# Last routed-attention batch: transposed probabilities spread over two PSUM banks and two evacuating engines, with an earlier scatter

A Trainium2 kernel in raw Bass, reviewed for correctness before it was run.

## The reference

~~~python
import numpy as np
import jax
import jax.numpy as jnp
def _softmax(x, axis=-1):
    return jax.nn.softmax(x, axis=axis)
def _gelu(x):
    return jax.nn.gelu(x, approximate=True)
def _silu(x):
    return jax.nn.silu(x)
def _sigmoid(x):
    return jax.nn.sigmoid(x)
def _layernorm(x, axis=-1, eps=1e-05):
    m = jnp.mean(x, axis=axis, keepdims=True)
    v = jnp.var(x, axis=axis, keepdims=True)
    return (x - m) / jnp.sqrt(v + eps)
def _scatter_add(tgt, idx, src, axis=0):
    return tgt.at[idx].add(src)
def _segment_sum(src, seg, n):
    return jax.ops.segment_sum(src, seg, n)
kernel_name = 'mk_adaln_d1_jaxref_r8_296332'
def setup_inputs(seed: int=0):
    np.random.seed(seed)
    _w = jnp.asarray
    def _L0_attn_setup():
        import jax, jax.numpy as jnp
        import numpy as np
        import math
        DK = 128
        key = jax.random.key(seed)
        k1, k2 = jax.random.split(key)
        x = jax.random.normal(k1, (4, 256, 128), dtype=jnp.float32)
        W = jax.random.normal(k2, (128, 3 * DK), dtype=jnp.float32) * (1.0 / math.sqrt(128))
        b = jnp.zeros((3 * DK,), dtype=jnp.float32)
        return {'x': x, 'W': W, 'b': b}
    _L0_attn_in = _L0_attn_setup()
    def _L0_ffn_setup():
        import jax, jax.numpy as jnp
        import numpy as np
        B, N, D = (4, 1024, 128)
        HEADS, DH = (8, 64)
        HID = HEADS * DH
        WIN = 128
        NQ, NKV = (128, 256)
        EPS, N_ITERS, FETCH_K = (1.0, 50, 9.0 / 8.0)
        SCALE = DH ** (-0.5)
        def rmsnorm(x, gamma):
            norm = jnp.maximum(jnp.linalg.norm(x, axis=-1, keepdims=True), 1e-12)
            return x / norm * x.shape[-1] ** 0.5 * gamma
        def coor_descent(s, k):
            logk = jnp.log(jnp.asarray(k, s.dtype))
            def body(_, ab):
                a, b = ab
                a = EPS * (logk - jax.nn.logsumexp((s + b) / EPS, axis=-1, keepdims=True))
                b = -jax.nn.relu(s + a)
                return (a, b)
            a, b = jax.lax.fori_loop(0, N_ITERS, body, (jnp.zeros_like(s[..., :1]), -s))
            return jnp.exp((s + a + b) / EPS)
        def route(x, routing_token, num_tokens):
            s = jnp.einsum('bnd,d->bn', x, routing_token)
            k = min(num_tokens * FETCH_K, x.shape[1])
            scores = coor_descent(s, k)
            sel_scores, sel_idx = jax.lax.top_k(scores, num_tokens)
            sel_scores = sel_scores + jax.lax.stop_gradient(1.0 - sel_scores)
            return (sel_scores, sel_idx)
        def light_local_attn(x, gamma, wq, wkv, wo):
            b, n, d = x.shape
            xn = rmsnorm(x, gamma)
            q = xn @ wq
            k, v = jnp.split(xn @ wkv, 2, axis=-1)
            def win(t):
                return t.reshape(b, n // WIN, WIN, HEADS, DH).transpose(0, 1, 3, 2, 4)
            q, k, v = (win(q) * SCALE, win(k), win(v))
            attn = jax.nn.softmax(jnp.einsum('bwhid,bwhjd->bwhij', q, k), axis=-1)
            out = jnp.einsum('bwhij,bwhjd->bwhid', attn, v)
            out = out.transpose(0, 1, 3, 2, 4).reshape(b, n, HID)
            return out @ wo
        def heavy_attn(xq, context, scores_kv, gamma, wq, wkv_t, wo):
            b, nq, d = xq.shape
            nkv = context.shape[1]
            xqn = rmsnorm(xq, gamma)
            ctx = rmsnorm(context, gamma)[:, None]
            q = (xqn @ wq).reshape(b, nq, HEADS, DH).transpose(0, 2, 1, 3) * SCALE
            kvw = wkv_t.reshape(1, HEADS, 2 * DH, d)
            kv = jnp.einsum('rhdi,brni->brhnd', kvw, ctx)
            k, v = jnp.split(kv, 2, axis=-1)
            v = v * scores_kv[:, None, None, :, None]
            k = k.reshape(b, HEADS, nkv, DH)
            v = v.reshape(b, HEADS, nkv, DH)
            attn = jax.nn.softmax(jnp.einsum('bhid,bhjd->bhij', q, k), axis=-1)
            out = jnp.einsum('bhij,bhjd->bhid', attn, v)
            out = out.transpose(0, 2, 1, 3).reshape(b, nq, HID)
            return out @ wo
        key = jax.random.key(seed)
        ks = jax.random.split(key, 10)
        lin = lambda k, shape, fan: jax.random.normal(k, shape, jnp.float32) * fan ** (-0.5)
        return dict(x=jax.random.normal(ks[0], (B, N, D), jnp.float32), gamma_light=jnp.ones((D,), jnp.float32), wq_light=lin(ks[1], (D, HID), D), wkv_light=lin(ks[2], (D, 2 * HID), D), wo_light=lin(ks[3], (HID, D), HID), q_routing_token=jax.random.normal(ks[4], (D,), jnp.float32), kv_routing_token=jax.random.normal(ks[5], (D,), jnp.float32), gamma_heavy=jnp.ones((D,), jnp.float32), wq_heavy=lin(ks[6], (D, HID), D), wkv_heavy=lin(ks[7], (2 * HID, D), D), wo_heavy=lin(ks[8], (HID, D), HID))
    _L0_ffn_in = _L0_ffn_setup()
    _L0_c = _w((lambda *s: np.random.randn(*s).astype(np.float32) * 0.05)(16, 128))
    _L0_wmod = _w((lambda *s: np.random.randn(*s).astype(np.float32) * 0.05)(128, 6 * 128) * 128 ** (-0.5))
    _d = {'L0_attn_x': _L0_attn_in['x'], 'L0_attn_W': _L0_attn_in['W'], 'L0_attn_b': _L0_attn_in['b'], 'L0_ffn_gamma_light': _L0_ffn_in['gamma_light'], 'L0_ffn_wq_light': _L0_ffn_in['wq_light'], 'L0_ffn_wkv_light': _L0_ffn_in['wkv_light'], 'L0_ffn_wo_light': _L0_ffn_in['wo_light'], 'L0_ffn_q_routing_token': _L0_ffn_in['q_routing_token'], 'L0_ffn_kv_routing_token': _L0_ffn_in['kv_routing_token'], 'L0_ffn_gamma_heavy': _L0_ffn_in['gamma_heavy'], 'L0_ffn_wq_heavy': _L0_ffn_in['wq_heavy'], 'L0_ffn_wkv_heavy': _L0_ffn_in['wkv_heavy'], 'L0_ffn_wo_heavy': _L0_ffn_in['wo_heavy'], 'L0_c': _L0_c, 'L0_wmod': _L0_wmod}
    _x0 = _d['L0_attn_x']
    _d['L0_attn_x'] = jax.random.normal(jax.random.fold_in(jax.random.key(seed), 1), (16, 256, 128), dtype=_x0.dtype)
    del _x0
    return _d
def reference(L0_attn_x, L0_attn_W, L0_attn_b, L0_ffn_gamma_light, L0_ffn_wq_light, L0_ffn_wkv_light, L0_ffn_wo_light, L0_ffn_q_routing_token, L0_ffn_kv_routing_token, L0_ffn_gamma_heavy, L0_ffn_wq_heavy, L0_ffn_wkv_heavy, L0_ffn_wo_heavy, L0_c, L0_wmod):
    def _L0_attn_ref(x, W, b):
        import jax, jax.numpy as jnp
        import numpy as np
        import math
        DK = 128
        qkv = jnp.einsum('btc,cd->btd', x, W) + b
        q, k, v = jnp.split(qkv, 3, axis=-1)
        scale = 1.0 / math.sqrt(DK)
        weights = jnp.einsum('btc,bTc->btT', q, k) * scale
        T = weights.shape[-1]
        mask = jnp.tril(jnp.ones((T, T), dtype=jnp.float32))
        logits = jnp.where(mask == 0, jnp.float32(-9000000000000000.0), weights)
        attention = jax.nn.softmax(logits, axis=-1)
        values = jnp.einsum('btT,bTc->btc', attention, v)
        return values
    def _L0_ffn_ref(x, gamma_light, wq_light, wkv_light, wo_light, q_routing_token, kv_routing_token, gamma_heavy, wq_heavy, wkv_heavy, wo_heavy):
        import jax, jax.numpy as jnp
        import numpy as np
        B, N, D = (4, 1024, 128)
        HEADS, DH = (8, 64)
        HID = HEADS * DH
        WIN = 128
        NQ, NKV = (128, 256)
        EPS, N_ITERS, FETCH_K = (1.0, 50, 9.0 / 8.0)
        SCALE = DH ** (-0.5)
        def rmsnorm(x, gamma):
            norm = jnp.maximum(jnp.linalg.norm(x, axis=-1, keepdims=True), 1e-12)
            return x / norm * x.shape[-1] ** 0.5 * gamma
        def coor_descent(s, k):
            logk = jnp.log(jnp.asarray(k, s.dtype))
            def body(_, ab):
                a, b = ab
                a = EPS * (logk - jax.nn.logsumexp((s + b) / EPS, axis=-1, keepdims=True))
                b = -jax.nn.relu(s + a)
                return (a, b)
            a, b = jax.lax.fori_loop(0, N_ITERS, body, (jnp.zeros_like(s[..., :1]), -s))
            return jnp.exp((s + a + b) / EPS)
        def route(x, routing_token, num_tokens):
            s = jnp.einsum('bnd,d->bn', x, routing_token)
            k = min(num_tokens * FETCH_K, x.shape[1])
            scores = coor_descent(s, k)
            sel_scores, sel_idx = jax.lax.top_k(scores, num_tokens)
            sel_scores = sel_scores + jax.lax.stop_gradient(1.0 - sel_scores)
            return (sel_scores, sel_idx)
        def light_local_attn(x, gamma, wq, wkv, wo):
            b, n, d = x.shape
            xn = rmsnorm(x, gamma)
            q = xn @ wq
            k, v = jnp.split(xn @ wkv, 2, axis=-1)
            def win(t):
                return t.reshape(b, n // WIN, WIN, HEADS, DH).transpose(0, 1, 3, 2, 4)
            q, k, v = (win(q) * SCALE, win(k), win(v))
            attn = jax.nn.softmax(jnp.einsum('bwhid,bwhjd->bwhij', q, k), axis=-1)
            out = jnp.einsum('bwhij,bwhjd->bwhid', attn, v)
            out = out.transpose(0, 1, 3, 2, 4).reshape(b, n, HID)
            return out @ wo
        def heavy_attn(xq, context, scores_kv, gamma, wq, wkv_t, wo):
            b, nq, d = xq.shape
            nkv = context.shape[1]
            xqn = rmsnorm(xq, gamma)
            ctx = rmsnorm(context, gamma)[:, None]
            q = (xqn @ wq).reshape(b, nq, HEADS, DH).transpose(0, 2, 1, 3) * SCALE
            kvw = wkv_t.reshape(1, HEADS, 2 * DH, d)
            kv = jnp.einsum('rhdi,brni->brhnd', kvw, ctx)
            k, v = jnp.split(kv, 2, axis=-1)
            v = v * scores_kv[:, None, None, :, None]
            k = k.reshape(b, HEADS, nkv, DH)
            v = v.reshape(b, HEADS, nkv, DH)
            attn = jax.nn.softmax(jnp.einsum('bhid,bhjd->bhij', q, k), axis=-1)
            out = jnp.einsum('bhij,bhjd->bhid', attn, v)
            out = out.transpose(0, 2, 1, 3).reshape(b, nq, HID)
            return out @ wo
        b = x.shape[0]
        light_out = light_local_attn(x, gamma_light, wq_light, wkv_light, wo_light)
        scores_q, idx_q = route(x, q_routing_token, NQ)
        scores_kv, idx_kv = route(x, kv_routing_token, NKV)
        routed_q = jnp.take_along_axis(x, idx_q[..., None], axis=1)
        routed_kv = jnp.take_along_axis(x, idx_kv[..., None], axis=1)
        routed_out = heavy_attn(routed_q, routed_kv, scores_kv, gamma_heavy, wq_heavy, wkv_heavy, wo_heavy)
        routed_out = routed_out * scores_q[..., None]
        heavy_out = jnp.zeros_like(x).at[jnp.arange(b)[:, None], idx_q].set(routed_out)
        return light_out + heavy_out
    x = L0_attn_x
    mod = (_silu(L0_c) @ L0_wmod).reshape(L0_c.shape[0], 6, 1, -1)
    sa, ca, ga, sb, cb, gb = (mod[:, 0], mod[:, 1], mod[:, 2], mod[:, 3], mod[:, 4], mod[:, 5])
    ga = (2 * (ga >= 0) - 1) * jnp.maximum(jnp.abs(ga), 0.25)
    gb = (2 * (gb >= 0) - 1) * jnp.maximum(jnp.abs(gb), 0.25)
    h = _layernorm(x, axis=-1) * (1 + ca) + sa
    x = x + ga * _L0_attn_ref(h, L0_attn_W, L0_attn_b)
    h = _layernorm(x, axis=-1) * (1 + cb) + sb
    x = x + gb * _L0_ffn_ref(h, L0_ffn_gamma_light, L0_ffn_wq_light, L0_ffn_wkv_light, L0_ffn_wo_light, L0_ffn_q_routing_token, L0_ffn_kv_routing_token, L0_ffn_gamma_heavy, L0_ffn_wq_heavy, L0_ffn_wkv_heavy, L0_ffn_wo_heavy)
    return x
_drawn_inputs = setup_inputs
def setup_inputs(seed=0):
    import zlib
    import numpy as np
    out = dict(_drawn_inputs(seed))
    spreads = {'L0_attn_b': (0.0, 0.307),
     'L0_ffn_gamma_light': (1.0, 0.6),
     'L0_ffn_gamma_heavy': (1.0, 0.6)}
    factors = {'L0_ffn_q_routing_token': 2.956, 'L0_ffn_kv_routing_token': 8.0}
    for name, (base, spread) in spreads.items():
        noise = np.random.default_rng([zlib.crc32(name.encode()), seed]).standard_normal(out[name].shape)
        drawn = base * np.exp(spread * noise) if base else spread * noise
        out[name] = jnp.asarray(drawn.astype(out[name].dtype))
    for name, factor in factors.items():
        out[name] = (out[name] * factor).astype(out[name].dtype)
    return out
~~~

## The kernel before

This version passed the check below.

Parts that the change does not touch are left out, as marked.

~~~python
from contextlib import ExitStack
import numpy as np
import concourse.bass as bass
from concourse import mybir
from concourse.alu_op_type import AluOpType as ALU
ACT = mybir.ActivationFunctionType
AX = mybir.AxisListType
F32 = mybir.dt.float32
F32R = mybir.dt.float32r
U32 = mybir.dt.uint32
P = 128
B, N, D = 16, 256, 128
C = N // P
HEADS, DH = 8, 64
HID = HEADS * DH
NQ = 128
K_Q, K_KV = NQ * 9 / 8, float(N)
CD_ITERS = 50
LN_EPS = 1e-5
MASKED = -9.0e15
ATTN_SCALE = float(D) ** -0.5
HEAD_SCALE = float(DH) ** -0.5
PAIRS = B // 2
# ... lines 24 to 27 left out
A_AT = [5 * b // 2 for b in range(B)]
SCORES_AT = A_AT[-1] + 12
H0 = SCORES_AT + 29
L0 = H0 - 4 * B
END = H0 + 4 * B + 16
def run_slots(stages):
    for t in range(END):
        for phase, lag, f, *unit in stages:
# ... lines 36 to 44 left out
def adaln_routed_attention(nc, x, w_attn, b_attn, gamma_l, wq_l, wkv_l, wo_l, q_tok, kv_tok,
                           gamma_h, wq_h, wkv_h, wo_h, c, wmod, out):
    with ExitStack() as ctx:
        def sb(name, shape, dt=F32):
            return ctx.enter_context(nc.sbuf_tensor(name, shape, dt))
        def sem(name):
            return ctx.enter_context(nc.semaphore(name))
        ps = [ctx.enter_context(nc.psum_tensor(f"bank{i}", [P, 512], F32)) for i in range(8)]
        xh_dram = nc.dram_tensor("xh_scratch", [B * N, D], F32).ap()
        mod_rows_dram = nc.dram_tensor("mod_rows_scratch", [B, 4, D], F32).ap()
        out_rows = out.rearrange("b n d -> (b n) d")
        X = sb("X", [P, B, C, D])
# ... lines 57 to 82 left out
        R = 2 * B
# ... lines 84 to 120 left out
        QT = [sb(f"QT{i}", [P, 4, N]) for i in two]
        KT = [sb(f"KT{i}", [P, 4, N]) for i in two]
        V = [sb(f"V{i}", [P, C, HID]) for i in two]
# ... lines 124 to 129 left out
        sb = lambda name, shape, dt=F32: early.enter_context(nc.sbuf_tensor(name, shape, dt))
# ... lines 131 to 147 left out
        sb = late
        pr = [sb(f"pr{i}", [P, 512]) for i in range(4)]
        pt = [sb(f"pt{i}", [P, 512]) for i in range(4)]
        oT = [sb(f"oT{i}", [P, 4, P]) for i in two]
        s_rows = sb("s_rows", [R, N])
        smax = sb("smax", [R, 1])
# ... lines 154 to 166 left out
        xg = [sb(f"xg{i}", [NQ, D]) for i in two]
        xq = [sb(f"xq{i}", [P, NQ]) for i in two]
        rt = [sb(f"rt{i}", [NQ, D]) for i in two]
        x_in = [sem(f"x_in{i}") for i in range(4)]
# ... lines 171 to 173 left out
        mod_in = [sem(f"mod_in{i}") for i in range(2)]
        g_const, g_tab = sem("g_const"), sem("g_tab")
        st1_done, mv1_sums, mv1_parts, ve1_done, rs1_done, nm1_done = (
            sem("st1_done"), sem("mv1_sums"), sem("mv1_parts"), sem("ve1_done"), sem("rs1_done"), sem("nm1_done"))
        c_exp, c_den, c_act, cT_ps, cT_sb = sem("c_exp"), sem("c_den"), sem("c_act"), sem("cT_ps"), sem("cT_sb")
        col_ps, row_ps, col_sb, row_sb, gate_done, fix_done = (
            sem("col_ps"), sem("row_ps"), sem("col_sb"), sem("row_sb"), sem("gate_done"), sem("fix_done"))
        w_small, w_ps, w_scaled, w_hi, w_split = (
            sem("w_small"), sem("w_ps"), sem("w_scaled"), sem("w_hi"), sem("w_split"))
        a = {n: sem("a_" + n) for n in (
            "xl", "hp", "hT", "qkp", "vp", "qkT", "v", "Sp", "sm", "nmx", "p", "PTp", "PT", "Op", "ri",
            "ao", "x1", "st", "mv", "ve", "rs", "nm", "hn", "hm", "h2", "ss", "ssc", "rn", "s4", "S", "xh",
            "xhd0", "xhd1", "xp", "xhi", "xlo")}
        r = {n: sem("r_" + n) for n in (
            "Sd", "Sp", "rows", "smax", "c", "t", "e", "u", "ln", "na", "sc", "top", "at", "left", "w1", "w", "t1", "selp",
            "selT")}
        lt = {n: sem("l_" + n) for n in (
            "qkp", "vp", "qka", "qkd", "va", "vd", "Sp", "mx", "p", "ri", "pn", "PTp", "PT", "Op", "oTa", "oTd", "outp",
            "fin", "x", "st")}
        hv = {n: sem("h_" + n) for n in (
            "xg0", "xg1", "xqp", "xq", "qp", "q", "kp", "ka", "kd", "vp", "v", "Sp", "mx", "p", "ri", "pn",
            "PTp", "PT", "Op", "oT", "outp", "fin", "out0", "out1")}
        block = ctx.enter_context(nc.Block())
        MOD_FIRST = 4
        ROUNDS = NQ // 8
        HEAVY_PIECES = (4, 6)
        ACT_PT = SCORES_AT - L0 - 6
        SCORE_BANKS = ((0, 7), (2, 3))
        VALUE_BANKS = (6, 4)
        U_FIRST = float(np.float32(np.exp(40.0)))
        SEGMENTS = (0, 17, 33, CD_ITERS - 1)
        ITERATIONS_AT = {SCORES_AT + at: (n, n + count) for at, n, count in (
            (3, 0, 6), (4, 6, 6), (5, 12, 5), (8, 17, 6), (9, 23, 6), (10, 29, 4), (13, 33, 6), (14, 39, 6), (15, 45, 4))}
        LN_AT = [SCORES_AT + at for at in (6, 11, 16)]
        TOP_AT = SCORES_AT + 18
        PACK_AT = TOP_AT + ROUNDS // 2
        A_LAGS = {"s": 4, "x": 13, "h": 2, "qk": 3, "o": 7, "p": 5, "v": 4}
        A_BANKS = {"x": 5, "h": 5, "s": 1, "o": 1, "p": 5, "qk": 1, "v": 5}
        FILL_BANKS = {"x": 6, "h": 5, "s": 2, "o": 3, "p": 4, "qk": 1, "v": 5}
        def a_bank(use, b):
            return (FILL_BANKS if A_AT[b] + A_LAGS[use] < L0 else A_BANKS)[use]
        def evacuation(use, b):
            name, per_batch = {"x": ("xlo", 1), "h": ("hT", 1), "p": ("PT", 1), "v": ("v", 1),
                               "s": ("sm", 2), "o": ("ao", 2), "qk": ("qkT", 2)}[use]
            return a[name], per_batch * (b + 1)
        def emptied(use, b):
            order = sorted((A_AT[i] + lag, n, u, i) for i in range(B) for n, (u, lag) in enumerate(A_LAGS.items())
                           if a_bank(u, i) == a_bank(use, b))
            n = [(u, i) for _, _, u, i in order].index((use, b))
            return evacuation(*order[n - 1][2:]) if n else (None, 0)
        def filled(use):
            last = [b for b in range(B) if A_AT[b] + A_LAGS[use] < L0]
            return evacuation(use, last[-1]) if last else (None, 0)
        @block.sync
        def _(sp):
# ... lines 229 to 248 left out
            def store_light(b):
                sp.wait_ge(lt["x"], b + 1)
                sp.dma_start(out[b].rearrange("(c p) d -> p c d", p=P), X[:, b]).then_inc(lt["st"], 16)
            run_slots([("A", 13, keep_rows), ("L", 12, store_light)])
            sp.wait_ge(lt["st"], 16 * B)
            for k in range(2):
                sp.wait_ge(hv[f"out{k}"], 16 * PAIRS)
        @block.gpsimd
        def _(pool):
            pool.memset(ident[:, :], 0.0).then_inc(g_const, 1)
            pool.memset(mask[:, :], 0.0).then_inc(g_const, 1)
            pool.memset(neg_half[:, :], -0.5).then_inc(g_const, 1)
# ... lines 261 to 265 left out
            pool.wait_ge(g_const, 7)
            pool.affine_select(ident[:, :], ident[:, :], pattern=[[-1, P]], compare_op=ALU.not_equal, fill=1.0,
                               base=0, channel_multiplier=1).then_inc(g_tab, 1)
            pool.affine_select(mask[:, 0:P], mask[:, 0:P], pattern=[[-1, P]], compare_op=ALU.is_ge, fill=MASKED,
# ... lines 270 to 311 left out
            def xhat(b):
# ... lines 313 to 316 left out
                pool.tensor_tensor(xhs[k][:, :, :], h2[k][:, :, :], rn[k][:, :, None].broadcast_to([P, C, D]), ALU.mult)\
                    .then_inc(a["xh"], 1)
            def normalise(b, u):
                g = 4 * b + u
                pool.wait_ge(lt["ri"], g + 1)
                q = pr[u][:, :].rearrange("p (h t) -> p h t", h=4)
                pool.tensor_tensor(q, q, rinv[u][:, :, None].broadcast_to([P, 4, P]), ALU.mult)\
                    .then_inc(lt["pn"], 1)
            def add_light(b):
                pool.wait_ge(lt["fin"], b + 1)
                pool.tensor_tensor(X[:, b], X[:, b], tmp[b % 2][:, :, :], ALU.add).then_inc(lt["x"], 1)
            def normalise_h(b, u):
                g = 4 * b + u
                pool.wait_ge(hv["ri"], g + 1)
                q = pr[u][:, :].rearrange("p (h t) -> p h t", h=2)
                pool.tensor_tensor(q, q, rinv[u][:, 0:2, None].broadcast_to([P, 2, N]), ALU.mult)\
                    .then_inc(hv["pn"], 1)
            def gather_rows(b):
                at_least(pool, hv["xqp"], b - 1)
                pool.indirect_dma_start(xg[b % 2][:, :], None, xh_dram, bass.IndirectOffsetOnAxis(rows_at[:, b:b + 1], 0))\
                    .then_inc(hv[f"xg{b % 2}"], 16)
            def gather_first(t):
                if t == H0 - 1:
                    pool.wait_ge(r["selT"], 1)
                    for i in range(2):
                        pool.wait_ge(a[f"xhd{i}"], 8 * B)
                    gather_rows(0)
            def gather(b):
                if b + 1 < B:
                    gather_rows(b + 1)
            def scatter(b):
                pool.wait_ge(hv["fin"], b + 1)
                if b == 0:
                    pool.wait_ge(lt["st"], 16 * B)
                pool.indirect_dma_start(out_rows, bass.IndirectOffsetOnAxis(rows_at[:, b:b + 1], 0), rt[b % 2][:, :], None,
                                        compute_op=ALU.add).then_inc(hv[f"out{b % 2}"], 16)
            run_slots([("L", 5, normalise, 1), ("A", 12, xhat), ("L", 13, add_light), ("A", 8, ln2_rstd),
                       ("T", 0, gather_first), ("H", 9, normalise_h, 3), ("L", 4, normalise, 0), ("A", 11, rms),
                       ("A", 7, residual), ("H", 6, normalise_h, 0), ("H", 6, normalise_h, 1), ("H", 6, normalise_h, 2),
                       ("H", 1, gather), ("L", 6, normalise, 3), ("H", 19, scatter), ("L", 5, normalise, 2),
                       ("A", 9, modulate)])
        @block.scalar
        def _(act):
            act.preload_act_table_set("natural_log_exp_and_others")
            act.dma_start(c_sb[:, :], c).then_inc(c_in, 16)
            act.dma_start(wmod_sb[:, :], wmod).then_inc(wmod_in, 16)
            for j in range(2):
                act.dma_start(b_col[:, j:j + 1], b_attn[j * D:(j + 1) * D].rearrange("(p a) -> p a", a=1)).then_inc(col_in, 16)
            act.wait_ge(c_in, 16)
            act.activation(c_e[:, :], c_sb[:, :], ACT.Exp, scale=-1.0).then_inc(c_exp, 1)
            act.dma_start(gam_col[:, 0:1], gamma_l.rearrange("(p a) -> p a", a=1)).then_inc(gam_in, 16)
            act.dma_start(gam_col[:, 1:2], gamma_h.rearrange("(p a) -> p a", a=1)).then_inc(gam_in, 16)
            act.wait_ge(col_sb, 2)
            rs1_bc = rs1[:, :].rearrange("p (b c) -> p b c", c=C)
            nm1_bc = nm1[:, :].rearrange("p (b c) -> p b c", c=C)
            def ln1(b):
                k = b % 2
                act.wait_ge(nm1_done, 1 if b < 4 else 2)
                at_least(act, a["hp"], b - 1)
                for i in range(C):
                    act.activation(xl[k][:, i, :], X[:, b, i, :], ACT.Identity, bias=nm1_bc[:, b, i:i + 1],
# ... lines 378 to 400 left out
            def exps_a(b):
                k = b % 2
                act.wait_ge(a["nmx"], b + 1)
                at_least(act, a["PTp"], b - 1)
                at_least(act, a["ri"], b - 1)
                act.activation(sm[k][:, 0:P], sm[k][:, 0:P], ACT.Exp, bias=nmxa[k][:, 0:1],
# ... lines 407 to 409 left out
            def pt_evac_a(b):
                act.wait_ge(a["PTp"], b + 1)
                at_least(act, a["Op"], b - 1)
                act.activation(pta[b % 2][:, :], ps[a_bank("p", b)][:, 0:3 * P], ACT.Copy).then_inc(a["PT"], 1)
            def squares(b):
                k = b % 2
# ... lines 416 to 436 left out
            def project_evac(b, j):
                act.wait_ge(lt["qkp"], 4 * b + 2 * j + 1)
                at_least(act, lt["Sp"], 2 * (b - 1))
                act.activation((QT, KT)[j][b % 2][:, 0:2, :], ps[0][:, :].rearrange("p (c t) -> p c t", c=2), ACT.Copy)\
                    .then_inc(lt["qka"], 1)
            def q_evac_l(b):
                project_evac(b, 0)
            def k_evac_l(b):
                project_evac(b, 1)
            def v_evac_l(b):
                act.wait_ge(lt["vp"], 2 * b + 1)
                at_least(act, lt["Op"], 2 * (b - 2) + 1)
                act.activation(V[b % 2][:, 0, :], ps[0][:, :], ACT.Copy).then_inc(lt["va"], 1)
            def o_evac(b):
                act.wait_ge(lt["Op"], 2 * b + 1)
                at_least(act, lt["outp"], b)
                act.activation(oT[0][:, :, :], ps[6][:, :].rearrange("p (q t) -> p q t", q=4), ACT.Copy)\
                    .then_inc(lt["oTa"], 1)
            def exps(b, u):
                g = 4 * b + u
                act.wait_ge(lt["mx"], g + 1)
                at_least(act, lt["PTp"], g - 3)
                bank = SCORE_BANKS[u // 2][u % 2]
                for i in range(4):
                    act.activation(pr[u][:, i * P:(i + 1) * P], ps[bank][:, i * P:(i + 1) * P], ACT.Exp,
                                   bias=nmx[u][:, i:i + 1],
                                   accum_out=sums[u][:, i:i + 1]).then_inc(lt["p"], 1)
            def pt_evac_act(b, u):
                g = 4 * b + u
                if g < ACT_PT:
                    return
                act.wait_ge(lt["PTp"], g + 1)
                at_least(act, lt["Op"], g // 2 - 1)
                act.wait_ge(lt["PT"], g)
                act.activation(pt[u][:, :], ps[4][:, :], ACT.Copy).then_inc(lt["PT"], 1)
            def xq_evac(b):
                act.wait_ge(hv["xqp"], b + 1)
                act.activation(xq[b % 2][:, :], ps[1][:, 0:NQ], ACT.Copy).then_inc(hv["xq"], 1)
            def k_evac_h(b):
                act.wait_ge(hv["kp"], 2 * b + 1)
                if b < 2:
# ... lines 478 to 480 left out
                    .then_inc(hv["ka"], 1)
            def q_evac_h(b):
                act.wait_ge(hv["qp"], b + 1)
                if b < 2:
                    act.wait_ge(lt["Sp"], 2 * (B - 1 + b))
                at_least(act, hv["Sp"], 2 * (b - 1))
                act.activation(QT[b % 2][:, :, 0:NQ], ps[0][:, :].rearrange("p (c t) -> p c t", c=4), ACT.Copy)\
                    .then_inc(hv["q"], 1)
            def exps_h(b, u):
                g = 4 * b + u
                act.wait_ge(hv["mx"], g + 1)
                if g < 4:
                    act.wait_ge(lt["PTp"], 4 * B - 3 + g)
                at_least(act, hv["PTp"], g - 3)
                bank = SCORE_BANKS[u // 2][u % 2]
                for i in range(2):
                    act.activation(pr[u][:, i * N:(i + 1) * N], ps[bank][:, i * N:(i + 1) * N], ACT.Exp,
                                   bias=nmx[u][:, i:i + 1],
                                   accum_out=sums[u][:, i:i + 1]).then_inc(hv["p"], 1)
            def pt_evac_h(b, u):
                g = 4 * b + u
                act.wait_ge(hv["PTp"], g + 1)
                if g == 0:
                    act.wait_ge(lt["Op"], 2 * B)
                at_least(act, hv["Op"], b)
                act.activation(pt[u][:, :], ps[4][:, :], ACT.Copy).then_inc(hv["PT"], 1)
            run_slots([("A", 6, pt_evac_a), ("H", 8, pt_evac_h, 3), ("H", 3, k_evac_h), ("L", 7, pt_evac_act, 2),
                       ("A", 5, exps_a), ("T", 0, cd_act), ("H", 6, exps_h, 3), ("L", 6, pt_evac_act, 1),
                       ("A", 2, h_evac), ("L", 5, exps, 2), ("L", 3, k_evac_l), ("H", 5, exps_h, 1), ("L", 2, q_evac_l),
                       ("L", 4, exps, 0), ("H", 6, pt_evac_h, 0), ("A", 13, xt_hi), ("H", 5, exps_h, 2),
                       ("A", 3, qk_evac), ("H", 1, xq_evac), ("L", 7, pt_evac_act, 3), ("L", 4, exps, 1),
                       ("L", 6, exps, 3), ("A", 10, squares), ("L", 5, pt_evac_act, 0), ("A", 1, ln1),
                       ("H", 2, q_evac_h), ("L", 9, o_evac), ("H", 7, pt_evac_h, 2), ("H", 4, exps_h, 0), ("A", 9, ln2),
                       ("H", 6, pt_evac_h, 1), ("L", 4, v_evac_l)])
        @block.tensor
        def _(pe):
            def triple(out, weights, moving, start=True, stop=True):
                pe.matmul(out, weights[1], moving[0], start=start, stop=False)
                pe.matmul(out, weights[0], moving[1], start=False, stop=False)
                return pe.matmul(out, weights[0], moving[0], start=False, stop=stop)
            pe.wait_ge(g_tab, 1)
            pe.wait_ge(c_act, 1)
            pe.transpose(ps[4][:, 0:B], c_s[:, :], ident[0:B, 0:B]).then_inc(cT_ps, 1)
            pe.wait_ge(cT_sb, 1)
            pe.wait_ge(wmod_in, 16)
# ... lines 526 to 531 left out
            def heavy_piece(t):
                if t not in HEAVY_PIECES:
                    return
                n = HEAVY_PIECES.index(t)
                if n == 0:
                    pe.wait_ge(col_sb, 2)
                    pe.wait_ge(wh_in, 80)
                else:
                    pe.wait_ge(w_split, 4)
                for q in range(4):
                    mm = pe.transpose(ps[7][:, q * P:(q + 1) * P], (wk_hT, wv_hT)[n][:, q, :], ident[:, :])
                mm.then_inc(w_ps, 1)
            def h_transpose(b):
                pe.wait_ge(a["xl"], 2 * b + 2)
                at_least(pe, *emptied("h", b))
                for i in range(C):
                    mm = pe.transpose(ps[a_bank("h", b)][:, i * P:(i + 1) * P], xl[b % 2][:, i, :], ident[:, :])
                mm.then_inc(a["hp"], 1)
            def query_key(b):
# ... lines 551 to 566 left out
            def p_transpose_a(b):
                pe.wait_ge(a["p"], 2 * b + 2)
                at_least(pe, *emptied("p", b))
                for i in range(3):
                    mm = pe.transpose(ps[a_bank("p", b)][:, i * P:(i + 1) * P], sm[b % 2][:, i * P:(i + 1) * P], ident[:, :])
                mm.then_inc(a["PTp"], 1)
            def values_a(b):
                k = b % 2
                pe.wait_ge(a["PT"], b + 1)
                pe.wait_ge(a["v"], b + 1)
                at_least(pe, *emptied("o", b))
                pe.matmul(ps[a_bank("o", b)][:, 0:P], pta[k][:, 0:P], va[k][:, 0, :], start=True, stop=True)
                pe.matmul(ps[a_bank("o", b)][:, P:2 * P], pta[k][:, P:2 * P], va[k][:, 0, :], start=True, stop=False)
                pe.matmul(ps[a_bank("o", b)][:, P:2 * P], pta[k][:, 2 * P:3 * P], va[k][:, 1, :], start=False, stop=True)\
                    .then_inc(a["Op"], 1)
            def x_transpose(b):
                pe.wait_ge(a["xh"], b + 1)
# ... lines 584 to 589 left out
            def selection(t):
# ... lines 591 to 596 left out
                if t == PACK_AT:
# ... lines 598 to 600 left out
                    mm.then_inc(r["selp"], 1)
            def project_half(bank, weights, half, b):
                for i in range(2):
                    c = 2 * half + i
# ... lines 605 to 641 left out
            def p_transpose(b, u):
# ... lines 643 to 648 left out
                else:
                    pe.wait_ge(lt["PT"], g)
                for i in range(4):
                    mm = pe.transpose(ps[4][:, i * P:(i + 1) * P], pr[u][:, i * P:(i + 1) * P], ident[:, :])
                mm.then_inc(lt["PTp"], 1)
            def values(b):
                if b == 0:
# ... lines 656 to 659 left out
                for w in range(C):
                    pe.wait_ge(lt["PT"], 4 * b + 2 * w + 2)
                    if w == 1:
                        pe.wait_ge(lt["vd"], b + 1)
                    for q in range(4):
                        for i in range(2):
                            h = 2 * q + i
                            mm = pe.matmul(ps[VALUE_BANKS[w]][i * DH:(i + 1) * DH, q * P:(q + 1) * P],
                                           V[b % 2][:, w, h * DH:(h + 1) * DH],
                                           pt[2 * w + i][:, q * P:(q + 1) * P], start=True, stop=True)
                    mm.then_inc(lt["Op"], 1)
            def out_light(b):
                if b == 0:
                    pe.wait_ge(wo_in, 32)
                for w in range(C):
                    pe.wait_ge(lt[("oTa", "oTd")[w]], b + 1)
                    for q in range(4):
                        mm = pe.matmul(ps[6][:, w * D:(w + 1) * D], oT[w][:, q, :], wo_l_sb[:, q, :], start=(q == 0), stop=(q == 3))
                mm.then_inc(lt["outp"], 1)
            def row_transpose(b):
                pe.wait_ge(hv[f"xg{b % 2}"], 16 * (b // 2 + 1))
                if b == 0:
                    pe.wait_ge(r["selT"], 2)
                at_least(pe, hv["xq"], b)
                pe.transpose(ps[1][:, 0:NQ], xg[b % 2][:, :], ident[:, :]).then_inc(hv["xqp"], 1)
            def project_q(b):
                pe.wait_ge(hv["xq"], b + 1)
                if b == 0:
                    pe.wait_ge(lt["va"], B)
                    pe.wait_ge(w_scaled, 1)
                at_least(pe, hv["v"], 2 * b - 1)
                for c in range(4):
                    mm = pe.matmul(ps[0][:, c * NQ:(c + 1) * NQ], QH_w[:, c * P:(c + 1) * P], xq[b % 2][:, :],
                                   start=True, stop=True)
                mm.then_inc(hv["qp"], 1)
# ... lines 695 to 707 left out
                           [v[:, :] for v in VH_w]).then_inc(hv["vp"], 1)
            def scores_h(b):
                pe.wait_ge(hv["q"], b + 1)
                pe.wait_ge(hv["ka"], b + 1)
                pe.wait_ge(hv["kd"], b + 1)
                for n in range(2):
                    if n == 1:
                        if b == 0:
                            pe.wait_ge(lt["p"], 16 * B)
                        at_least(pe, hv["p"], 8 * b)
                    for m in range(2):
                        for i in range(2):
                            rows, c = slice(i * DH, (i + 1) * DH), 2 * n + m
                            mm = pe.matmul(ps[SCORE_BANKS[n][i]][:, m * N:(m + 1) * N], QT[b % 2][rows, c, 0:NQ],
                                           KT[b % 2][rows, c, :], start=True, stop=True)
                    mm.then_inc(hv["Sp"], 1)
            def p_transpose_h(b, u):
                g = 4 * b + u
                pe.wait_ge(hv["pn"], g + 1)
                if g == 0:
                    pe.wait_ge(lt["oTd"], B)
                at_least(pe, hv["PT"], g)
                for i in range(4):
                    mm = pe.transpose(ps[4][:, i * P:(i + 1) * P], pr[u][:, i * P:(i + 1) * P], ident[:, :])
                mm.then_inc(hv["PTp"], 1)
            def values_h(b):
                pe.wait_ge(hv["v"], 2 * b + 2)
                if b == 0:
                    pe.wait_ge(lt["fin"], B)
                at_least(pe, hv["oT"], b)
                for n in range(2):
                    pe.wait_ge(hv["PT"], 4 * b + 2 * n + 2)
                    for m in range(2):
                        for w in range(C):
                            for i in range(2):
                                c = 2 * n + m
                                h = 2 * c + i
                                mm = pe.matmul(ps[6][i * DH:(i + 1) * DH, c * NQ:(c + 1) * NQ],
                                               V[b % 2][:, w, h * DH:(h + 1) * DH],
                                               pt[2 * n + i][:, (2 * m + w) * P:(2 * m + w + 1) * P],
                                               start=(w == 0), stop=(w == C - 1))
                mm.then_inc(hv["Op"], 1)
            def out_heavy(b):
                pe.wait_ge(hv["oT"], b + 1)
                if b == 0:
                    pe.wait_ge(a["xlo"], B)
                at_least(pe, hv["fin"], b)
                for q in range(4):
                    mm = pe.matmul(ps[5][:, 0:D], oT[b % 2][:, q, :], wo_h_sb[:, q, :], start=(q == 0), stop=(q == 3))
                mm.then_inc(hv["outp"], 1)
            run_slots([("H", 12, out_heavy), ("L", 2, project_q_l), ("L", 9, values), ("L", 8, p_transpose, 3),
                       ("A", 6, p_transpose_a), ("L", 4, scores), ("H", 8, p_transpose_h, 3), ("A", 4, scores_a),
                       ("L", 5, project_v), ("T", 0, heavy_piece), ("H", 1, row_transpose), ("H", 7, p_transpose_h, 1),
# ... lines 761 to 766 left out
        def _(dve):
# ... lines 768 to 836 left out
            def weights(t):
# ... lines 838 to 845 left out
                elif t - 1 in HEAVY_PIECES:
                    n = HEAVY_PIECES.index(t - 1)
                    dve.wait_ge(w_ps, n + 1)
                    split((KH_w, VH_w)[n], ps[7][:, :], gam_col[:, 1:2], 3 + n)
            def late_mean(t):
                if t == 2:
                    neg_mean_rstd(1, 4, B)
# ... lines 853 to 873 left out
            def attn_out(b):
                k = b % 2
                dve.wait_ge(a["ri"], b + 1)
                dve.wait_ge(a["Op"], b + 1)
                if b in (0, MOD_FIRST):
                    dve.wait_ge(mod_in[b // MOD_FIRST], 16)
                at_least(dve, a["x1"], b - 1)
                for i in range(C):
                    dve.scalar_tensor_tensor(ao[k][:, i, :], ps[a_bank("o", b)][:, i * P:(i + 1) * P], rinva[k][:, i:i + 1],
                                             mod_bc[:, b, 0, :], ALU.mult, ALU.mult).then_inc(a["ao"], 1)
            def ln2_stats(b):
                dve.wait_ge(a["x1"], b + 1)
                for i in range(C):
# ... lines 887 to 920 left out
            def project_evac(b, j):
                dve.wait_ge(lt["qkp"], 4 * b + 2 * j + 2)
                at_least(dve, lt["Sp"], 2 * (b - 1))
                dve.tensor_copy((QT, KT)[j][b % 2][:, 2:4, :],
                                ps[7][:, :].rearrange("p (c t) -> p c t", c=2)).then_inc(lt["qkd"], 1)
            def q_evac_l(b):
                project_evac(b, 0)
            def k_evac_l(b):
# ... lines 929 to 933 left out
            def o_evac_l(b):
                dve.wait_ge(lt["Op"], 2 * b + 2)
                at_least(dve, lt["outp"], b)
                dve.tensor_copy(oT[1][:, :, :], ps[VALUE_BANKS[1]][:, :].rearrange("p (q t) -> p q t", q=4))\
                    .then_inc(lt["oTd"], 1)
            def neg_max(b, u):
                g = 4 * b + u
                dve.wait_ge(lt["Sp"], g // 2 + 1)
                dve.tensor_reduce(nmx[u][:, :], ps[SCORE_BANKS[u // 2][u % 2]][:, :].rearrange("p (h t) -> p h t", h=4),
                                  AX.X, ALU.max, negate=True).then_inc(lt["mx"], 1)
            def recip(b, u):
                g = 4 * b + u
                dve.wait_ge(lt["p"], 4 * g + 4)
                dve.reciprocal(rinv[u][:, :], sums[u][:, :]).then_inc(lt["ri"], 1)
            def pt_evac(b, u):
                g = 4 * b + u
                if g >= ACT_PT:
                    return
                dve.wait_ge(lt["PTp"], g + 1)
                at_least(dve, lt["Op"], g // 2 - 1)
                dve.tensor_copy(pt[u][:, :], ps[4][:, :]).then_inc(lt["PT"], 1)
            def finish_light(b):
                dve.wait_ge(lt["outp"], b + 1)
                at_least(dve, lt["x"], b - 1)
                dve.tensor_tensor(tmp[b % 2][:, :, :], ps[6][:, 0:C * D].rearrange("p (c d) -> p c d", c=C),
                                  mod_bc[:, b, 3:4, :].broadcast_to([P, C, D]), ALU.mult).then_inc(lt["fin"], 1)
            def score_rows():
                dve.wait_ge(a["S"], B)
# ... lines 962 to 992 left out
            def top_round(n):
                src = score if n == 0 else left[(n + 1) % 2]
                if n == 0:
                    dve.wait_ge(r["sc"], 1)
                else:
                    dve.wait_ge(r["left"], n)
                dve.max(top_all[:, 8 * n:8 * n + 8], src[:, :]).then_inc(r["top"], 1)
# ... lines 1000 to 1033 left out
            def select_2(t):
                iterations(t, 1)
                if TOP_AT <= t < PACK_AT:
                    top_round(2 * (t - TOP_AT) + 1)
            def select_3(t):
                iterations(t, 2)
                if t == SCORES_AT:
                    score_rows()
                if t in LN_AT[0:2]:
                    cd_rebase(LN_AT.index(t))
                if t == LN_AT[2]:
                    cd_end()
                if t == TOP_AT:
                    weights_kv()
            def k_evac_h(b):
                dve.wait_ge(hv["kp"], 2 * b + 2)
                if b < 2:
                    dve.wait_ge(lt["Sp"], 2 * (B - 1 + b))
                at_least(dve, hv["Sp"], 2 * (b - 1))
                dve.tensor_copy(KT[b % 2][:, 2:4, :], ps[0][:, :].rearrange("p (c t) -> p c t", c=2)).then_inc(hv["kd"], 1)
            def v_evac_h(b):
                if b < 2:
                    dve.wait_ge(lt["Op"], 2 * (B - 1 + b))
                at_least(dve, hv["Op"], b - 1)
                for w in range(C):
                    dve.wait_ge(hv["vp"], 2 * b + w + 1)
                    dve.tensor_scalar(V[b % 2][:, w, :], ps[SCORE_BANKS[0][w]][:, :], selT[:, w, B + b:B + b + 1], None,
                                      ALU.mult).then_inc(hv["v"], 1)
            def neg_max_h(b, u):
                g = 4 * b + u
                dve.wait_ge(hv["Sp"], g // 2 + 1)
                dve.tensor_reduce(nmx[u][:, 0:2], ps[SCORE_BANKS[u // 2][u % 2]][:, :].rearrange("p (h t) -> p h t", h=2),
                                  AX.X, ALU.max, negate=True).then_inc(hv["mx"], 1)
            def recip_h(b, u):
                g = 4 * b + u
                dve.wait_ge(hv["p"], 2 * g + 2)
                dve.reciprocal(rinv[u][:, 0:2], sums[u][:, 0:2]).then_inc(hv["ri"], 1)
            def o_evac_h(b):
                dve.wait_ge(hv["Op"], b + 1)
                if b < 2:
                    dve.wait_ge(lt["outp"], B)
                at_least(dve, hv["outp"], b - 1)
                dve.tensor_copy(oT[b % 2][:, :, :], ps[6][:, :].rearrange("p (q t) -> p q t", q=4)).then_inc(hv["oT"], 1)
            def finish_heavy(b):
                k = b % 2
                dve.wait_ge(hv["outp"], b + 1)
                at_least(dve, hv[f"out{k}"], 16 * (b // 2))
                dve.scalar_tensor_tensor(rt[k][:, :], ps[5][:, 0:D], selT[:, 2, b:b + 1], mod_bc[:, b, 3, :],
                                         ALU.mult, ALU.mult).then_inc(hv["fin"], 1)
            run_slots([("H", 4, k_evac_h), ("T", 0, late_mean), ("H", 5, recip_h, 0), ("H", 4, neg_max_h, 0),
                       ("H", 5, neg_max_h, 3), ("L", 6, neg_max, 3), ("H", 6, recip_h, 1), ("L", 9, o_evac_l),
                       ("A", 5, neg_max_a), ("T", 0, select_1), ("L", 4, neg_max, 0), ("L", 5, recip, 1),
                       ("A", 11, route), ("H", 4, neg_max_h, 1), ("A", 5, v_evac), ("L", 7, recip, 3),
                       ("A", 8, ln2_stats), ("L", 2, q_evac_l), ("L", 4, neg_max, 1), ("H", 7, recip_h, 3),
                       ("A", 8, aggregate), ("A", 4, mask_max), ("A", 11, norm_squares), ("L", 5, v_evac_l),
                       ("H", 12, finish_heavy), ("H", 6, recip_h, 2), ("L", 7, pt_evac, 2), ("A", 9, neg_mean_rstd2),
                       ("T", 0, select_2), ("H", 4, neg_max_h, 2), ("T", 0, weights), ("L", 3, k_evac_l),
                       ("A", 11, keep_scores), ("A", 7, attn_out), ("H", 6, v_evac_h), ("A", 8, var_eps),
                       ("L", 5, pt_evac, 0), ("H", 10, o_evac_h), ("L", 5, recip, 2), ("T", 0, select_3),
                       ("A", 13, xt_lo), ("L", 6, pt_evac, 1), ("L", 4, recip, 0), ("L", 7, pt_evac, 3),
                       ("A", 5, recip_a), ("L", 11, finish_light), ("L", 4, neg_max, 2)])
_INS = ["L0_attn_x", "L0_attn_W", "L0_attn_b", "L0_ffn_gamma_light", "L0_ffn_wq_light", "L0_ffn_wkv_light",
        "L0_ffn_wo_light", "L0_ffn_q_routing_token", "L0_ffn_kv_routing_token", "L0_ffn_gamma_heavy",
        "L0_ffn_wq_heavy", "L0_ffn_wkv_heavy", "L0_ffn_wo_heavy", "L0_c", "L0_wmod"]
def kernel(**inputs):
    import numpy as _np
    import concourse.bacc as _bacc
    from concourse import mybir as _mybir
    from concourse.bass_utils import run_bass_kernel_spmd as _run
    nc = _bacc.Bacc("TRN2", target_bir_lowering=False, num_devices=1)
    arrays, args = {}, []
    for name in _INS:
        arr = _np.ascontiguousarray(inputs[name])
        arrays[f"in_{name}"] = arr
        args.append(nc.dram_tensor(f"in_{name}", arr.shape, _mybir.dt.from_np(arr.dtype), kind="ExternalInput").ap())
    out = nc.dram_tensor("out", (B, N, D), F32, kind="ExternalOutput").ap()
    adaln_routed_attention(nc, *args, out)
    r = _run(nc, [arrays], core_ids=[0])
    return r.results[0]["out"]
~~~

## The change

The last heavy batch has no later work behind which to hide its chain of transpose, evacuate, transpose through bank 4. For that batch the odd units go through bank 1, which is free once the last `xq` is out, and VectorE evacuates them under a new semaphore `PTd`. ScalarE keeps the even units in bank 4. The last reciprocal is taken one slot earlier and the scatter moves from lag 19 to lag 17, so the tail of the kernel gets shorter.

~~~diff
--- before.py
+++ after.py
@@ -191,16 +191,17 @@
             "qkp", "vp", "qka", "qkd", "va", "vd", "Sp", "mx", "p", "ri", "pn", "PTp", "PT", "Op", "oTa", "oTd", "outp",
             "fin", "x", "st")}
         hv = {n: sem("h_" + n) for n in (
             "xg0", "xg1", "xqp", "xq", "qp", "q", "kp", "ka", "kd", "vp", "v", "Sp", "mx", "p", "ri", "pn",
-            "PTp", "PT", "Op", "oT", "outp", "fin", "out0", "out1")}
+            "PTp", "PT", "PTd", "Op", "oT", "outp", "fin", "out0", "out1")}
         block = ctx.enter_context(nc.Block())
         MOD_FIRST = 4
         ROUNDS = NQ // 8
         HEAVY_PIECES = (4, 6)
         ACT_PT = SCORES_AT - L0 - 6
         SCORE_BANKS = ((0, 7), (2, 3))
         VALUE_BANKS = (6, 4)
+        LAST_PT_BANKS = (4, 1)
         U_FIRST = float(np.float32(np.exp(40.0)))
         SEGMENTS = (0, 17, 33, CD_ITERS - 1)
         ITERATIONS_AT = {SCORES_AT + at: (n, n + count) for at, n, count in (
             (3, 0, 6), (4, 6, 6), (5, 12, 5), (8, 17, 6), (9, 23, 6), (10, 29, 4), (13, 33, 6), (14, 39, 6), (15, 45, 4))}
@@ -352,9 +353,9 @@
                                         compute_op=ALU.add).then_inc(hv[f"out{b % 2}"], 16)
             run_slots([("L", 5, normalise, 1), ("A", 12, xhat), ("L", 13, add_light), ("A", 8, ln2_rstd),
                        ("T", 0, gather_first), ("H", 9, normalise_h, 3), ("L", 4, normalise, 0), ("A", 11, rms),
                        ("A", 7, residual), ("H", 6, normalise_h, 0), ("H", 6, normalise_h, 1), ("H", 6, normalise_h, 2),
-                       ("H", 1, gather), ("L", 6, normalise, 3), ("H", 19, scatter), ("L", 5, normalise, 2),
+                       ("H", 1, gather), ("H", 17, scatter), ("L", 6, normalise, 3), ("L", 5, normalise, 2),
                        ("A", 9, modulate)])
         @block.scalar
         def _(act):
             act.preload_act_table_set("natural_log_exp_and_others")
@@ -498,8 +499,12 @@
                                    bias=nmx[u][:, i:i + 1],
                                    accum_out=sums[u][:, i:i + 1]).then_inc(hv["p"], 1)
             def pt_evac_h(b, u):
                 g = 4 * b + u
+                if b == B - 1 and u % 2:
+                    return
+                if b == B - 1:
+                    g = 4 * b + u // 2
                 act.wait_ge(hv["PTp"], g + 1)
                 if g == 0:
                     act.wait_ge(lt["Op"], 2 * B)
                 at_least(act, hv["Op"], b)
@@ -725,19 +730,32 @@
                 g = 4 * b + u
                 pe.wait_ge(hv["pn"], g + 1)
                 if g == 0:
                     pe.wait_ge(lt["oTd"], B)
-                at_least(pe, hv["PT"], g)
+                bank = 4
+                if b == B - 1:
+                    bank = LAST_PT_BANKS[u % 2]
+                    if u % 2:
+                        pe.wait_ge(hv["xq"], B)
+                        at_least(pe, hv["PTd"], u // 2)
+                    else:
+                        pe.wait_ge(hv["PT"], 4 * b + u // 2)
+                else:
+                    at_least(pe, hv["PT"], g)
                 for i in range(4):
-                    mm = pe.transpose(ps[4][:, i * P:(i + 1) * P], pr[u][:, i * P:(i + 1) * P], ident[:, :])
+                    mm = pe.transpose(ps[bank][:, i * P:(i + 1) * P], pr[u][:, i * P:(i + 1) * P], ident[:, :])
                 mm.then_inc(hv["PTp"], 1)
             def values_h(b):
                 pe.wait_ge(hv["v"], 2 * b + 2)
                 if b == 0:
                     pe.wait_ge(lt["fin"], B)
                 at_least(pe, hv["oT"], b)
                 for n in range(2):
-                    pe.wait_ge(hv["PT"], 4 * b + 2 * n + 2)
+                    if b == B - 1:
+                        pe.wait_ge(hv["PT"], 4 * b + n + 1)
+                        pe.wait_ge(hv["PTd"], n + 1)
+                    else:
+                        pe.wait_ge(hv["PT"], 4 * b + 2 * n + 2)
                     for m in range(2):
                         for w in range(C):
                             for i in range(2):
                                 c = 2 * n + m
@@ -1058,8 +1076,13 @@
                 for w in range(C):
                     dve.wait_ge(hv["vp"], 2 * b + w + 1)
                     dve.tensor_scalar(V[b % 2][:, w, :], ps[SCORE_BANKS[0][w]][:, :], selT[:, w, B + b:B + b + 1], None,
                                       ALU.mult).then_inc(hv["v"], 1)
+            def pt_evac_last(b, u):
+                if b == B - 1:
+                    dve.wait_ge(hv["PTp"], 4 * b + u + 1)
+                    dve.wait_ge(hv["Op"], b)
+                    dve.tensor_copy(pt[u][:, :], ps[LAST_PT_BANKS[1]][:, :]).then_inc(hv["PTd"], 1)
             def neg_max_h(b, u):
                 g = 4 * b + u
                 dve.wait_ge(hv["Sp"], g // 2 + 1)
                 dve.tensor_reduce(nmx[u][:, 0:2], ps[SCORE_BANKS[u // 2][u % 2]][:, :].rearrange("p (h t) -> p h t", h=2),
@@ -1067,8 +1090,14 @@
             def recip_h(b, u):
                 g = 4 * b + u
                 dve.wait_ge(hv["p"], 2 * g + 2)
                 dve.reciprocal(rinv[u][:, 0:2], sums[u][:, 0:2]).then_inc(hv["ri"], 1)
+            def recip_late(b):
+                if b < B - 1:
+                    recip_h(b, 3)
+            def recip_last(b):
+                if b == B - 1:
+                    recip_h(b, 3)
             def o_evac_h(b):
                 dve.wait_ge(hv["Op"], b + 1)
                 if b < 2:
                     dve.wait_ge(lt["outp"], B)
@@ -1079,18 +1108,18 @@
                 dve.wait_ge(hv["outp"], b + 1)
                 at_least(dve, hv[f"out{k}"], 16 * (b // 2))
                 dve.scalar_tensor_tensor(rt[k][:, :], ps[5][:, 0:D], selT[:, 2, b:b + 1], mod_bc[:, b, 3, :],
                                          ALU.mult, ALU.mult).then_inc(hv["fin"], 1)
-            run_slots([("H", 4, k_evac_h), ("T", 0, late_mean), ("H", 5, recip_h, 0), ("H", 4, neg_max_h, 0),
+            run_slots([("H", 7, pt_evac_last, 1), ("H", 8, pt_evac_last, 3), ("H", 4, k_evac_h), ("T", 0, late_mean), ("H", 5, recip_h, 0), ("H", 4, neg_max_h, 0),
                        ("H", 5, neg_max_h, 3), ("L", 6, neg_max, 3), ("H", 6, recip_h, 1), ("L", 9, o_evac_l),
                        ("A", 5, neg_max_a), ("T", 0, select_1), ("L", 4, neg_max, 0), ("L", 5, recip, 1),
                        ("A", 11, route), ("H", 4, neg_max_h, 1), ("A", 5, v_evac), ("L", 7, recip, 3),
-                       ("A", 8, ln2_stats), ("L", 2, q_evac_l), ("L", 4, neg_max, 1), ("H", 7, recip_h, 3),
+                       ("A", 8, ln2_stats), ("L", 2, q_evac_l), ("L", 4, neg_max, 1), ("H", 7, recip_late),
                        ("A", 8, aggregate), ("A", 4, mask_max), ("A", 11, norm_squares), ("L", 5, v_evac_l),
                        ("H", 12, finish_heavy), ("H", 6, recip_h, 2), ("L", 7, pt_evac, 2), ("A", 9, neg_mean_rstd2),
                        ("T", 0, select_2), ("H", 4, neg_max_h, 2), ("T", 0, weights), ("L", 3, k_evac_l),
                        ("A", 11, keep_scores), ("A", 7, attn_out), ("H", 6, v_evac_h), ("A", 8, var_eps),
-                       ("L", 5, pt_evac, 0), ("H", 10, o_evac_h), ("L", 5, recip, 2), ("T", 0, select_3),
+                       ("L", 5, pt_evac, 0), ("H", 6, recip_last), ("H", 10, o_evac_h), ("L", 5, recip, 2), ("T", 0, select_3),
                        ("A", 13, xt_lo), ("L", 6, pt_evac, 1), ("L", 4, recip, 0), ("L", 7, pt_evac, 3),
                        ("A", 5, recip_a), ("L", 11, finish_light), ("L", 4, neg_max, 2)])
 _INS = ["L0_attn_x", "L0_attn_W", "L0_attn_b", "L0_ffn_gamma_light", "L0_ffn_wq_light", "L0_ffn_wkv_light",
         "L0_ffn_wo_light", "L0_ffn_q_routing_token", "L0_ffn_kv_routing_token", "L0_ffn_gamma_heavy",
~~~

## The check

The check is the build for the chip, then a run in the instruction-level simulator with its race detector on. The run must end, and the outputs must be finite and agree with the reference within bounds. The ways it can end:

A. it passes
B. a data race: two accesses to the same memory (SBUF, PSUM or DRAM) that nothing orders, a PSUM bank conflict among them
C. a semaphore race: a wait that different increments can meet, or an increment or clear that is not ordered with a wait and can change what the wait sees
D. deadlock or hang: instructions wait on each other for ever, whether the build finds the cycle, the simulator stops, or the run times out
E. NaN or inf turns up in an output or on the way
F. wrong values: finite, but they differ from the reference by more than the check allows
G. a read of memory that was never written or still holds another tile's data, or an access out of bounds
H. the build refuses the kernel: no space, an operand or instruction that the hardware rules do not allow, or a check of the builder such as low-precision accumulation
I. the chip stops the program with an error

## The review, before the run

**Bank 4, ScalarE against TensorE, batch 15 (least trust).** After batches 0 to 14, `hv["PTp"]` and `hv["PT"]` both stand at 60. `p_transpose_h` still increments `PTp` once per unit.

TensorE must run the units in the order 0, 1, 2, 3. The old chain `at_least(pe, hv["PT"], g)` would have hung in any other order, and the visible stage entries agree. So `PTp` reads 61 after u=0 (bank 4), 62 after u=1 (bank 1), 63 after u=2 (bank 4) and 64 after u=3 (bank 1).

`pt_evac_h` now sets `g = 4 * b + u // 2` for this batch and then uses the same `g` in `act.wait_ge(hv["PTp"], g + 1)`.
- For u=0, g=60 and the wait is 61, which is right.
- For u=2, g=61 and the wait is 62. That value is reached by the transpose of u=1 into bank 1; the needed value is 63.

The index `u // 2` suits the counter of ScalarE evacuations (`PT`), but not the counter of transposes, which still counts all four.

No other line orders this read.
- The remaining wait, `at_least(act, hv["Op"], b)`, concerns batch 14.
- In ScalarE program order, u=2 comes right after u=0; the odd call returns at once.
- On the TensorE side, transpose u=2 waits for `pn` >= 63 and `PT` >= 61. The latter is the evacuation of u=0, not of u=2.

So `act.activation(pt[u][:, :], ps[4][:, :], ACT.Copy)` for u=2 and four transposes into `ps[4]` are unordered in either direction. They touch the same bank and all quadrants. The Trainium skill's PSUM page names a TensorE write beside a ScalarE read of one bank and quadrant as a collision.

If the read comes first, `pt[2]` receives the u=0 probabilities. `PT` still reaches 62, and `values_h` uses them for n=1. Those are finite, wrong values, but a race detector should report the unordered pair first.

**Bank 1.** The odd transposes wait for `hv["xq"]` >= 16, so the last row transpose has been read. The u=3 transpose waits for `PTd` >= 1, which is the evacuation of u=1. `pt_evac_last` waits for `PTp` 62 and 64, which match u=1 and u=3. Safe.

**`pt[1]`, `pt[3]`.** VectorE waits for `hv["Op"]` >= 15, so `values_h(14)` has read them. The earlier ScalarE write is ordered through `PT` and those matmuls. Safe.

**`values_h(15)`.** n=0 needs `PT` 61 and `PTd` 1; n=1 needs `PT` 62 and `PTd` 2. The counts fit what ScalarE and VectorE produce, but `PT` 62 inherits the early u=2 read.

**Hang.** ScalarE gives `PT` 61, so transpose u=2 can go. VectorE gives `PTd` 1, so u=3 can go. `recip_last` at lag 6 stands after `recip_h` 1 and 2 in the list, so `ri` keeps its order. It needs `exps_h(15,3)`, which needs `neg_max_h` at lag 5 and `PTp` 60. Pool's `normalise_h` 3 at H0+69 precedes `scatter(13)` in that slot. No cycle found.

**Scatter at lag 17.** It still waits for `fin` and, for batch 0, for every light store. Pool's last `add_light` is at H0+9, before H0+17. `finish_heavy(b)` waits for the scatter of b-2, so each `out0`/`out1` semaphore has one DMA in flight. Safe.

**Semaphores.** `PTp` is raised only by TensorE, `PT` only by ScalarE and `PTd` only by VectorE.

**Shapes and memory.** All copies are [128, 512] fp32 over one bank. Bank 4 is already written when read early, so there is no uninitialised read. There is no new SBUF or PSUM allocation. Numerics do not change otherwise.

Chances: A 3%, B 87%, C 2%, D 1%, E 0.5%, F 5%, G 1%, H 0.3%, I 0.2%.

Forecast: B

## The result

The version failed with a data race.

~~~text
PsumBankConflict: PSUM bank conflict (core 0): PE WRITE(bank4) and the earlier Activation READ(bank4) both use PSUM bank 4, partitions 0-31, and nothing orders them: the earlier instruction is Activation instruction #815 and engine PE is only synchronized with Activation instructions through #814. Two engines may not access one 2048-byte PSUM bank within the same 32-partition quadrant at the same time, reads included and whether or not their bytes overlap (here partitions 0-127 on Activation and 0-127 on PE): the bank is one single-ported RAM per partition and the hardware does not arbitrate. On trn2 the NEFF runs to completion and NRT reports TRAINIUM_NC_ERROR_TYPE_PSUM_COLLISION (NRT_EXEC_COMPLETED_WITH_ERR, code 1004), a colliding read can return corrupted data and a colliding Activation or DVE write is mostly dropped; measured for every pairing of a PE write, an Activation read or write and a DVE read or write in one block, clean across quadrants and across banks. Order the two with a semaphore wait, or put them on different banks. (neuron-cc's scheduler fences such pairs, in a pass concourse does not run; Tile serializes the accesses to each PSUM bank.)
Prior Instruction I-2637 : ACT Activation wait:S[h_Op]>=15 out=[dt.float32@pt2_set:[[512, 128], [1, 512]]] in=[dt.float32@bank4_set:[[512, 128], [1, 512]], 0, 1, 0] func=ActivationFunctionType.Copy  update:S[h_PT]++1
Current Instruction I-6370 :  PE Matmult wait:S[h_PT]>=61 out=[dt.float32@bank4_set:[[512, 128], [1, 128]]] in=[dt.float32@ident_set:[[128, 128], [1, 128]], dt.float32@pr2_set:[[512, 128], [1, 128]]] start_tensor_calc=True stop_tensor_calc=True is_transpose=True tile_size=(128, 128) tile_position=(0, 0) 
~~~

## The repair

A later version passed the same check. Against the failing version:

~~~diff
--- before.py
+++ after.py
@@ -496,20 +496,18 @@
                 bank = SCORE_BANKS[u // 2][u % 2]
                 for i in range(2):
                     act.activation(pr[u][:, i * N:(i + 1) * N], ps[bank][:, i * N:(i + 1) * N], ACT.Exp,
                                    bias=nmx[u][:, i:i + 1],
                                    accum_out=sums[u][:, i:i + 1]).then_inc(hv["p"], 1)
             def pt_evac_h(b, u):
                 g = 4 * b + u
                 if b == B - 1 and u % 2:
                     return
-                if b == B - 1:
-                    g = 4 * b + u // 2
                 act.wait_ge(hv["PTp"], g + 1)
                 if g == 0:
                     act.wait_ge(lt["Op"], 2 * B)
                 at_least(act, hv["Op"], b)
                 act.activation(pt[u][:, :], ps[4][:, :], ACT.Copy).then_inc(hv["PT"], 1)
             run_slots([("A", 6, pt_evac_a), ("H", 8, pt_evac_h, 3), ("H", 3, k_evac_h), ("L", 7, pt_evac_act, 2),
                        ("A", 5, exps_a), ("T", 0, cd_act), ("H", 6, exps_h, 3), ("L", 6, pt_evac_act, 1),
                        ("A", 2, h_evac), ("L", 5, exps, 2), ("L", 3, k_evac_l), ("H", 5, exps_h, 1), ("L", 2, q_evac_l),
                        ("L", 4, exps, 0), ("H", 6, pt_evac_h, 0), ("A", 13, xt_hi), ("H", 5, exps_h, 2),
~~~

## Why

**The fault.** For batch 15, `pt_evac_h` replaces its index with `g = 4 * b + u // 2` and then uses it in `act.wait_ge(hv["PTp"], g + 1)`. The index `u // 2` counts ScalarE's evacuations, of which this batch now has two. `PTp` counts TensorE's transposes, and `p_transpose_h` still raises it once for each of four units, whichever bank the unit goes to.

**The arithmetic.** Both `PTp` and `PT` stand at 60 when the transposes of batch 15 begin.
- `PTp` becomes 61 after u=0 (bank 4), 62 after u=1 (bank 1), 63 after u=2 (bank 4) and 64 after u=3 (bank 1).
- For u=0 the evacuation has g=60 and waits for 61, which is right.
- For u=2 it has g=61 and waits for 62. The transpose of u=1 into bank 1 meets that. The copy of bank 4 may start before u=2 has been transposed.

**The order of events.** The prior instruction in the message writes `pt2`, reads `bank4`, carries `wait:S[h_Op]>=15` and raises `h_PT`. That is the evacuation of u=2 in batch 15, since `at_least(act, hv["Op"], b)` gives 15 there. The current instruction is a transpose of `pr2` into bank 4 with `wait:S[h_PT]>=61`. That is the transpose of u=2, since `4 * b + u // 2` is 61.

So in the simulated run the read came before the write that should have produced its data.

The transpose waits for `PT` >= 61, which the u=0 evacuation supplies. It therefore knows ScalarE only up to that evacuation. This agrees with "only synchronized with Activation instructions through #814", with the u=2 copy as #815. Nothing orders that copy with the transpose, and both use bank 4 on partitions 0-127.

**The repair.** It deletes the two lines `if b == B - 1:` and `g = 4 * b + u // 2` in `pt_evac_h`, and nothing else. Now g is 62 for u=2 and the wait is 63, which only the u=2 transpose supplies. For u=0 the wait stays at 61. The only other use of `g` there is the test `g == 0`, which batch 15 never meets.

This is a cure and not a silencing. The chain for bank 4 becomes: transpose u=0, evacuate (`PT` 61), transpose u=2 (`PTp` 63), evacuate (`PT` 62). Each step waits for the one before it.

The other parts of the change remain in the version that passed: bank 1, `PTd`, `pt_evac_last`, `recip_last` and the scatter at lag 17. None of them had to be changed to remove the failure, though it is the transpose of u=1 into bank 1 that meets the low wait.

**Not settled.** The outputs of the failing version were not run to a comparison. From the code, a read that comes first fills `pt[2]` with the transposed probabilities of u=0, and `values_h` would apply them to heads 4 and 6 of batch 15. The message does not say which instruction #814 is; that it is the u=0 evacuation is inferred from the counts.

## On a chip

Yes, it would do harm. The Trainium skill's PSUM page reports that a TensorE write overlapping a ScalarE read of one bank and quadrant ends in status 1004 and mostly gives the reader wrong data; and by the code, a copy that runs early without overlapping still puts u=0's probabilities in `pt[2]`. No run on a chip is shown.

## The review in hindsight

The forecast was right and named the cause. The deciding step was to list the value of `PTp` after every unit with its bank, and to hold the wait of 62 against that list: "That value is reached by the transpose of u=1 into bank 1; the needed value is 63."

The second step looked for any other ordering. It showed that the u=2 transpose waits for the evacuation of u=0 and not of u=2. That is the `h_PT` >= 61 in the message, and the review's case "If the read comes first" is the order the tool saw.

The places it closed as safe (bank 1, `PTd`, the `values_h` counts, the scatter) are unchanged in the version that passed. No real flaw shows.

## What to carry to other kernels

When a change splits one chain of work between two engines, write down for each semaphore who still raises it and how often, then check every wait against that list. A consumer that now handles every second item has a new index for its own counter, but not for a producer's counter that still counts every item. With items alternating between two PSUM banks, a wait one too low can be met by the transpose into the other bank, so the kernel need not hang and can read its own bank too early.
